# A change to a kernel

A Trainium2 kernel in raw Bass. Each change is traced through the code before it is run; then its result is given, and at the end why.

## The inputs

From the reference program:

~~~python
kernel_name = 'mk_seq_preln_d2_jaxref_r8_c53f82'
~~~

The reference program's inputs, by name, type and shape:

~~~text
L0_attn_x: float32 [2, 1024, 256]
L0_attn_Wq: float32 [256, 256]
L0_attn_Wk: float32 [256, 256]
L0_attn_Wv: float32 [256, 256]
L0_attn_Wo: float32 [256, 256]
L0_ffn_weight: float32 [256, 256]
L0_ffn_gamma: float32 [256]
L0_ffn_beta: float32 [256]
L0_ffn_ln_weight: float32 [256]
L0_ffn_ln_bias: float32 [256]
L1_attn_W_Q: float32 [16, 256, 128]
L1_attn_W_K: float32 [16, 256, 128]
L1_attn_W_V: float32 [16, 256, 128]
L1_attn_W_O: float32 [16, 128, 256]
L1_attn_b_Q: float32 [16, 128]
L1_attn_b_K: float32 [16, 128]
L1_attn_b_V: float32 [16, 128]
L1_attn_b_O: float32 [256]
L1_ffn_gate_weight: float32 [64, 256]
L1_ffn_Wg: float32 [64, 176, 256]
L1_ffn_Wu: float32 [64, 176, 256]
L1_ffn_Wd: float32 [64, 256, 176]
L1_ffn_Sg: float32 [352, 256]
L1_ffn_Su: float32 [352, 256]
L1_ffn_Sd: float32 [256, 352]
~~~

## The kernel

This version passes the check below. Parts that the changes do not touch are left out, as marked.

~~~python
from contextlib import ExitStack
import numpy as np
import concourse.bass as bass
from concourse import mybir
F32 = mybir.dt.float32
F16 = mybir.dt.float16
BF16 = mybir.dt.bfloat16
U32 = mybir.dt.uint32
ALU = mybir.AluOpType
ACT = mybir.ActivationFunctionType
AX = mybir.AxisListType
ds = bass.ds
P = 128
B, S, D = 2, 1024, 256
T = B * S
NT = T // P
BT = S // P
DC = D // P
# ... lines 19 to 23 left out
E, M, C = 64, 176, 96
MH = M // 2
K, NG, TG = 6, 8, 3
GS = E // NG
MS = 352
SM = [(m, min(P, MS - m)) for m in range(0, MS, P)]
NMS = len(SM)
NEG = -1e30
OOB = 65536
ZD = 24
def constants():
# ... lines 35 to 41 left out
    mask = np.where(np.arange(P)[:, None] >= np.arange(P)[None, :], 0.0, NEG).astype(np.float32)
    before = (np.arange(P)[:, None] < np.arange(P)[None, :]).astype(np.float32)
    iota = np.broadcast_to(np.arange(C, dtype=np.float32), (P, C))
    token = np.arange(T, dtype=np.float32).reshape(NT, P).T
    last = np.where(np.arange(P) == C - 1, OOB, -T).astype(np.float32)[:, None]
# ... lines 47 to 51 left out
def build(nc, t_in, out):
    g = Prog()
    with ExitStack() as ctx:
        def sb(name, shape, dt=F32, c=ctx):
            return c.enter_context(nc.sbuf_tensor(name, shape, dt))
        made = {}
        def sem(name):
            if name not in made:
                made[name] = ctx.enter_context(nc.semaphore(name))
            return made[name]
        g.sb, g.sem, g.t = sb, sem, t_in
        g.bank = [ctx.enter_context(nc.psum_tensor(f"bank{i}", [P, 2, 512], F32)) for i in range(4)]
        g.x = sb("x", [P, NT, D])
        g.identf = sb("identf", [P, P])
# ... lines 66 to 119 left out
def norm(nc, g, tag, kind, loads=None, pool_work=None):
# ... lines 121 to 125 left out
    s_kept = g.sem(f"{tag}_stored") if kind == "keep" else None
    with ExitStack() as c:
# ... lines 128 to 130 left out
        tmp = g.sb(f"{tag}_tmp", [P, 2, NT], F32, c)
        xn = g.xn if kind == "keep" else g.sb(f"{tag}_xnb", [P, NT, D], F32, c)
# ... lines 133 to 135 left out
        with nc.Block() as block:
            def evac(eng, p):
                eng.wait_ge(s_tr, N0 // 2 + p + 1)
                for c_ in range(DC):
                    src = g.bank[p % 2][:, 0, c_ * 256:(c_ + 1) * 256]
                    dst = g.xT[:, c_, p * 256:(p + 1) * 256]
# ... lines 142 to 147 left out
                    elif kind == "ffn":
                        ins = eng.activation(dst, src, ACT.Identity, bias=g.lnb[:, c_:c_ + 1],
                                             scale=g.lnw[:, c_:c_ + 1])
# ... lines 151 to 156 left out
                def chained(ins):
                    nonlocal n
                    n += 1
                    ins.then_inc(s_ch, 1)
                    dve.wait_ge(s_ch, n)
# ... lines 162 to 246 left out
def ffn_weights(g, c):
    s_in, s_scale, s_ab, s_all, s_sg = [g.sem(f"fw_{n}") for n in ("in", "scale", "absmax", "all", "sign")]
# ... lines 249 to 251 left out
    def loads(sp):
        sp.dma_start(w[:, :, :], g.t["ffn_w"].rearrange("(c p) n -> p c n", p=P)).then_inc(s_in, 16)
        sp.dma_start(gam[:, :], g.t["gamma"].partition_broadcast(P)).then_inc(s_in, 16)
        sp.dma_start(g.beta[:, :], g.t["beta"].partition_broadcast(P)).then_inc(s_in, 16)
        sp.dma_start(g.lnw[:, :], g.t["ln_w"]).then_inc(s_in, 16)
        sp.dma_start(g.lnb[:, :], g.t["ln_b"]).then_inc(s_in, 16)
        sp.wait_ge(s_in, 80)
# ... lines 259 to 272 left out
def l0_buffers(nc, g, c0, c):
# ... lines 274 to 277 left out
    g.xT = g.sb("xT0", [P, DC, T], F32, c)
    g.w0 = g.sb("wqkv0", [P, DC, 3 * D], F32, c)
    g.rope = g.sb("rope", [P, BT, 2, DH0], F32, c)
    s_in = g.sem("q0_in")
    def loads(sp):
        sp.dma_start(g.w0[:, :, :], g.t["wqkv0"].rearrange("(c p) n -> p c n", p=P)).then_inc(s_in, 16)
        sp.dma_start(g.rope[:, :, :, :], g.t["c_rope"]).then_inc(s_in, 16)
        sp.dma_start(g.wo0[:, :, :], g.t["wo0"].rearrange("(c p) n -> p c n", p=P)).then_inc(s_in, 16)
        sp.wait_ge(s_in, 48)
    return loads
def l0_qkv(nc, g, sign, absmax, all_reduce, scaled):
    w, rope = g.w0, g.rope
    s_mm, s_sw = g.sem("q0_mm"), g.sem("q0_scaled")
    s_rot, s_v, s_add, s_hi, s_lo = [g.sem(f"q0_{n}") for n in ("rot", "v", "add", "hi", "lo")]
    with ExitStack() as c:
        rot = [g.sb(f"rot{i}", [P, 2, 2 * D], F32, c) for i in range(2)]
        with nc.Block() as block:
# ... lines 295 to 343 left out
            def _(pool):
                all_reduce(pool)
                for t in range(NT):
                    pool.wait_ge(s_rot, t + 1)
                    r = rot[t % 2]
                    pool.tensor_tensor(r[:, 0, :], r[:, 0, :], r[:, 1, :], ALU.add).then_inc(s_add, 1)
            @block.scalar
            def _(act):
                sign(act)
                for t in range(NT):
                    act.wait_ge(s_mm, t + 1)
                    hs = slice(t // BT * H, (t // BT + 1) * H)
                    act.activation(g.v0[:, hs, t % BT, :], g.bank[2 + t % 2][:, 0, 0:D].rearrange(
                        "p (h d) -> p h d", d=DH0), ACT.Copy).then_inc(s_v, 1)
                    act.wait_ge(s_add, t + 1)
# ... lines 359 to 362 left out
def l0_attention(nc, g, w_begin, w_split, w_load, w_store):
# ... lines 364 to 381 left out
    ORDER = (0, 7, 1, 6, 2, 5, 3, 4)
    EARLY = 6
    with ExitStack() as c:
# ... lines 385 to 407 left out
        with nc.Block() as block:
            @block.gpsimd
            def _(pool):
# ... lines 411 to 418 left out
                def fetch(m):
# ... lines 420 to 423 left out
                    q, k, done = qh[m % 4], kh[m % 2], w_in[m % 2]
                    for a in range(2):
                        src = g.qk[:, m:m + 1, :, 0, :].rearrange("p o t d -> p (o t) d")
                        pool.tensor_copy(q[:, :, a * 2 * DH0:(a + 1) * 2 * DH0], src).then_inc(done, 1)
                        src = g.qk[:, m:m + 1, :, 1, a * DH0:(a + 1) * DH0].rearrange("p o t d -> p (o t) d")
                        dst = k[:, :, a * 2 * DH0:(a + 1) * 2 * DH0].rearrange("p t (r d) -> p t r d", r=2)
                        pool.tensor_copy(dst, src.unsqueeze(2).to_broadcast([P, BT, 2, DH0])).then_inc(done, 1)
                    pool.memset(q[:, :, MC:MC + 1], 0.0).then_inc(done, 1)
# ... lines 432 to 481 left out
            def max_scores(pe, t, m, s):
# ... lines 483 to 489 left out
                for c4 in range(-(-(i + 1) // 4)):
                    w_ = min(4, i + 1 - 4 * c4) * P
# ... lines 492 to 523 left out
            def _(pe):
                pe.nop().then_inc(pv_ready, 1)
# ... lines 526 to 529 left out
                def step(which, p, n, s, h, k):
# ... lines 531 to 537 left out
                    for c4 in range(-(-width // 512)):
                        w_ = min(512, width - c4 * 512)
# ... lines 540 to 563 left out
            def _(act):
                def zt_copy(q):
                    act.wait_ge(pv_ready, q + 2)
                    act.activation(zts[:, :], zT, ACT.Copy).then_inc(zt_out, 1)
# ... lines 568 to 582 left out
            def _(dve):
# ... lines 584 to 588 left out
                def z_out(q, n0):
# ... lines 590 to 593 left out
                    for h, groups in ((0, range(CH)), *((1, range(j, j + 1)) for j in range(CH))):
                        at = slice(groups[0], groups[-1] + 1)
                        q0 = CH - 1 - groups[0] if h else 0
                        dst = g.zl[:, ds(n0 + h, 1), q0 * 2 * DH0:(q0 + len(groups)) * 2 * DH0].rearrange(
# ... lines 598 to 618 left out
def l1_weights(g, c):
# ... lines 620 to 623 left out
    scale = g.sb("pw_scale", [P, 1], F32, c)
    s_in, s_split, s_set = [g.sem(f"pw_in{i}") for i in range(2)], g.sem("pw_split"), g.sem("pw_set")
# ... lines 626 to 628 left out
    def done(q):
        return 3 * min(q, H) + 2 * max(q - H, 0)
    def begin(pool):
        pool.memset(scale[:, :], float(DH1) ** -0.5).then_inc(s_set, 1)
        pool.wait_ge(s_set, 1)
    def split(pool, q):
        n, at = width(q), done(q)
        pool.wait_ge(s_in[q % 2], 16 * (q // 2 + 1))
        if q < H:
            wq = w[q % 2].rearrange("p (c n) -> p c n", c=DC)[:, :, 0:P]
            pool.tensor_tensor(wq, wq, scale[:, :].unsqueeze(2).to_broadcast([P, DC, P]), ALU.mult).then_inc(s_split, 1)
# ... lines 640 to 647 left out
    def load(sp, q):
        if q >= 2:
            sp.wait_ge(s_split, done(q - 1))
        src = g.t["wqkv1"][q].rearrange("p c n -> p (c n)") if q < H else \
            g.t["wo1"][:, 2 * (q - H):2 * (q - H) + 2, :].rearrange("p h n -> p (h n)")
        sp.dma_start(w[q % 2][:, 0:width(q)], src).then_inc(s_in[q % 2], 16)
    def store(sp, q):
        sp.wait_ge(s_split, done(q + 1))
# ... lines 656 to 659 left out
PSCALE = 32768.0
NCH = 6
def l1_fetch(g, eng, n, par, first):
    sem = g.sem("a1_w_first") if first else g.sem(f"a1_w{par}")
# ... lines 664 to 666 left out
def l1_attention(nc, g, b):
    PREP = {0: 0, 1: 1, 3: 2, 4: 3, 6: 4, 7: 5}
    NBUF = 4
    ORDER = (7, 0, 6, 1, 5, 2, 4, 3)
    blocks = [i + 1 for i in ORDER]
    s_ready, m_ready, e_ready, r_ready, p_hi, p_lo, v_done, g_ready, g_hi, g_lo, z_hi, z_lo, b_ready = \
        [g.sem(f"a1_{n}") for n in ("scores", "max", "exp", "inv", "p_hi", "p_lo", "values", "prep", "prep_hi",
# ... lines 674 to 690 left out
    with ExitStack() as c:
        probs = [g.sb(f"a1{b}_p{i}", [P, max(blocks[i::NBUF]) * P], F32, c) for i in range(NBUF)]
        parts = [g.sb(f"a1{b}_ph{i}", [P, 2 * max(blocks[i::NBUF]) * P], F16, c) for i in range(NBUF)]
        turned = [g.sb(f"a1{b}_pt{i}", [P, 2 * max(blocks[i::NBUF]), P], F16, c) for i in range(NBUF)]
# ... lines 695 to 727 left out
        def prep_hi(act, k, par, n):
# ... lines 729 to 734 left out
            else:
                act.activation(prep_dst(k, par, 0), G_ps[k % 2], ACT.Copy).then_inc(g_hi, 1)
# ... lines 737 to 756 left out
        with nc.Block() as block:
            @block.sync
            def _(sp):
                for n in range(N0, N0 + H):
                    for j in range(BT):
                        w_ = 2 * blocks[j] * P
# ... lines 763 to 765 left out
                        sp.dma_start_transpose(turned[j % NBUF][:, 0:2 * blocks[j], :],
                                               parts[j % NBUF][:, 0:w_]).then_inc(pt_in[j % NBUF], 16)
            @block.gpsimd
            def _(pool):
                def next_weights(n, par):
# ... lines 771 to 774 left out
                    pool.tensor_tensor(g.bias[par][:, :], g.bqk[:, ds(hb, 1), :].rearrange("p o q -> p (o q)"),
                                       g.bscale[:, :], ALU.mult).then_inc(b_ready, 1)
                    l1_fetch(g, pool, hb, par, False)
                def head(eng, n, par, which, more):
                    for j in range(BT):
# ... lines 780 to 782 left out
                        eng.tensor_tensor(rinv[:, par, j:j + 1], rinv[:, par, j:j + 1], g.pscale[:, :],
                                          ALU.mult).then_inc(r_ready, 1)
# ... lines 785 to 792 left out
            def _(pe):
# ... lines 794 to 801 left out
                def scores(eng, n, par, at_start, j):
# ... lines 803 to 809 left out
                    for c4 in range(-(-nb // 4)):
                        w_ = min(4, nb - 4 * c4) * P
# ... lines 812 to 821 left out
                def values(eng, nn, par, j, at_start):
                    slot, half, i = j % NBUF, j // 4, ORDER[j]
                    if j == 0:
                        eng.wait_ge(g_lo, nn * NCH + 6)
                    if j % 4 == 0 and not (at_start and j == 0):
                        eng.wait_ge(z_lo, nn * 2 + half)
                    eng.wait_ge(pt_in[slot], nn * 32 + (16 * half + 16))
# ... lines 829 to 837 left out
                def head(eng, n, par, which):
                    for j in steps(which):
# ... lines 840 to 851 left out
                        if (e := earlier(which, j, LAG)) is not None:
                            jj, before = e
# ... lines 854 to 857 left out
            def _(act):
                for k in range(NCH):
                    prep_hi(act, k, 0, N0)
                def head(eng, n, par, which):
                    for j in steps(which):
                        if (e := earlier(which, j, LAG + 1)) is not None and e[0] in (3, 7):
                            jj, before = e
                            nn = n - 1 if before else n
                            eng.wait_ge(v_done, nn * BT + (jj + 1))
                            eng.activation(z_dst(nn, jj // 4, 0), z_src, ACT.Copy,
                                           scale=1.0 / PSCALE).then_inc(z_hi, 1)
                        if (e := prep_due(which, j)) is not None:
                            k, before = e
                            prep_hi(eng, k, par if before else 1 - par, n if before else n + 1)
                        if j < BT:
# ... lines 873 to 875 left out
                            w_ = blocks[j] * P
# ... lines 877 to 879 left out
                        if (e := earlier(which, j, 1)) is not None:
                            jj, before = e
                            nn, p_ = (n - 1, 1 - par) if before else (n, par)
                            slot, w_ = jj % NBUF, blocks[jj] * P
                            eng.wait_ge(r_ready, nn * BT + (jj + 1))
                            if not (which == "first" and b == 0 and jj < NBUF):
                                eng.wait_ge(pt_in[slot], nn * 32 + 16 * (jj // 4))
                            eng.activation(parts[slot][:, 0:w_], probs[slot][:, 0:w_], ACT.Copy,
                                           scale=rinv[:, p_, jj:jj + 1]).then_inc(p_hi, 1)
                all_heads(act, head)
            @block.vector
            def _(dve):
                def maximum(eng, n, par, j):
                    eng.wait_ge(s_ready, n * BT + (j + 1))
                    eng.tensor_reduce(negm[:, par, j:j + 1], S_ps[j % 4][:, 0:blocks[j] * P],
                                      AX.X, ALU.max, negate=True).then_inc(m_ready, 1)
# ... lines 896 to 898 left out
                def head(eng, n, par, which):
                    for j in steps(which):
                        if (e := earlier(which, j, 1)) is not None:
                            jj, before = e
# ... lines 903 to 905 left out
                        if (e := earlier(which, j, LAG + 1)) is not None and e[0] in (3, 7):
                            jj, before = e
                            nn = n - 1 if before else n
                            half = jj // 4
                            eng.wait_ge(z_hi, nn * 2 + (half + 1))
# ... lines 911 to 917 left out
                        if (e := prep_due(which, j)) is not None:
                            k, before = e
                            prep_lo(eng, k, par if before else 1 - par, n if before else n + 1)
                        if (e := earlier(which, j, 2)) is not None:
                            jj, before = e
                            nn, p_ = (n - 1, 1 - par) if before else (n, par)
                            slot, w_ = jj % NBUF, blocks[jj] * P
                            eng.wait_ge(p_hi, nn * BT + (jj + 1))
                            eng.scalar_tensor_tensor(parts[slot][:, w_:2 * w_], probs[slot][:, 0:w_],
                                                     rinv[:, p_, jj:jj + 1], parts[slot][:, 0:w_],
                                                     ALU.mult, ALU.subtract).then_inc(p_lo, 1)
                all_heads(dve, head)
def proj_out1(nc, g, b):
    PARTS = [(0, 0), (0, 1), (1, 0)]
    s_mm, s_add, s_bo, s_bv, s_c = [g.sem(f"o1_{n}") for n in ("mm", "add", "bo", "bv_part", "const")]
    N0 = b * BT
    with nc.Block() as block:
        @block.tensor
        def _(pe):
# ... lines 937 to 944 left out
            for n in range(BT):
                if n >= 2:
                    pe.wait_ge(s_add, N0 + n - 1)
# ... lines 948 to 954 left out
        def _(dve):
            if b == 0:
# ... lines 957 to 960 left out
                dve.tensor_tensor(g.bo[:, :], g.bank[0][:, 0, 0:D], g.bo[:, :], ALU.add).then_inc(s_c, 1)
            for n in range(BT):
# ... lines 963 to 965 left out
                dve.tensor_tensor(g.x[:, t, :], g.bank[2 + n % 2][:, 0, 0:D], g.x[:, t, :],
                                  ALU.add).then_inc(s_add, 1)
                if n:
                    dve.wait_ge(s_add, N0 + n)
                    dve.bn_stats(g.stats[:, t - 1, :], g.x[:, t - 1, :])
            dve.wait_ge(s_add, N0 + BT)
            dve.bn_stats(g.stats[:, b * BT + BT - 1, :], g.x[:, b * BT + BT - 1, :])
        @block.gpsimd
        def _(pool):
            pool.wait_ge(s_c, 1)
            for n in range(BT):
                pool.tensor_tensor(g.x[:, b * BT + n, :], g.x[:, b * BT + n, :], g.bo[:, :],
                                   ALU.add).then_inc(s_bo, 1)
def proj_out0(nc, g):
    s_t, s_c, s_mm, s_add, s_z = [g.sem(f"o0_{n}") for n in ("turn", "copy", "mm", "add", "z")]
    with ExitStack() as c:
        g.z = g.sb("z0", [P, NT, D], F32, c)
        zT = [g.sb(f"o0_zT{i}", [P, DC, P], F32, c) for i in range(2)]
        with nc.Block() as block:
            @block.tensor
            def _(pe):
                def out(n):
                    pe.wait_ge(s_c, n + 1)
                    if n >= 2:
                        pe.wait_ge(s_add, n - 1)
# ... lines 991 to 1006 left out
            def _(dve):
                def add(n):
                    dve.wait_ge(s_mm, n + 1)
                    dve.tensor_tensor(g.x[:, n, :], g.bank[2 + n % 2][:, 0, 0:D], g.x[:, n, :],
                                      ALU.add).then_inc(s_add, 1)
                def row_stats(n):
                    dve.wait_ge(s_add, n + 1)
# ... lines 1014 to 1028 left out
            def _(act):
                for t in range(NT):
                    b0 = t // BT
                    src = g.zl[:, b0 * H:(b0 + 1) * H, (t % BT) * DH0:(t % BT + 1) * DH0]
                    act.activation(g.z[:, t, :].rearrange("p (h d) -> p h d", d=DH0), src,
                                   ACT.Copy).then_inc(s_z, 1)
def l0_ffn(nc, g):
    s_mm, s_bt, s_add = [g.sem(f"f0_{n}") for n in ("mm", "beta", "add")]
    with nc.Block() as block:
        @block.tensor
        def _(pe):
            for t in range(NT):
                if t >= 4:
                    pe.wait_ge(s_add, t - 3)
# ... lines 1043 to 1047 left out
        def _(pool):
            for t in range(NT):
                pool.tensor_tensor(g.x[:, t, :], g.x[:, t, :], g.beta[:, :], ALU.add).then_inc(s_bt, 1)
        @block.vector
        def _(dve):
            for t in range(NT):
                dve.wait_ge(s_mm, t + 1)
                dve.wait_ge(s_bt, t + 1)
                dve.tensor_tensor(g.x[:, t, :], g.bank[t % 4][:, 0, 0:D], g.x[:, t, :], ALU.add).then_inc(s_add, 1)
                if t:
                    dve.wait_ge(s_add, t)
                    dve.bn_stats(g.stats[:, t - 1, :], g.x[:, t - 1, :])
            dve.wait_ge(s_add, NT)
            dve.bn_stats(g.stats[:, NT - 1, :], g.x[:, NT - 1, :])
def l1_buffers(nc, g, c2):
# ... lines 1063 to 1074 left out
    s_in, s_set, s_wo, b_ready = g.sem("l1_in"), g.sem("l1_set"), g.sem("l1_wo"), g.sem("a1_bias")
    def loads(sp):
        for n in range(2):
            l1_fetch(g, sp, n, n, True)
        sp.dma_start(g.bqk[:, :, :], g.t["b_QK"]).then_inc(s_in, 16)
        sp.dma_start(g.bv[:, :], g.t["b_V"]).then_inc(s_in, 16)
        sp.dma_start(g.bo[:, :], g.t["b_O"].partition_broadcast(P)).then_inc(s_in, 16)
        for a in range(2):
            sp.dma_start(g.wo1p[a].rearrange("p h n -> p (h n)"), g.wo1h[a]).then_inc(s_wo, 16)
        sp.wait_ge(s_wo, 32)
    def scales(pool):
        pool.memset(g.bscale[:, 0:1], float(DH1) ** -0.5).then_inc(s_set, 1)
        pool.memset(g.bscale[:, 1:2], 1.0).then_inc(s_set, 1)
        pool.memset(g.pscale[:, :], PSCALE).then_inc(s_set, 1)
        pool.wait_ge(s_set, 3)
        pool.wait_ge(s_in, 48)
        for n in range(2):
            pool.tensor_tensor(g.bias[n][:, :], g.bqk[:, n, :], g.bscale[:, :], ALU.mult).then_inc(b_ready, 1)
    return loads, scales
XB = 16
XG = 4
XP = 10
def moe(nc, g, out):
    with ExitStack() as c:
        g.xT = g.sb("xT1", [P, DC, T], F32, c)
        g.wk = g.sb("wk", [P, NT, 8], F32, c)
# ... lines 1101 to 1109 stand in the diff
            with ExitStack() as c3:
                router(nc, g, c3)
# ... lines 1112 to 1177 stand in the diff
            for t in range(NT):
                for c_ in range(DC):
                    ins = pe.matmul(logits[:, t, :], g.xT[:, c_, t * P:(t + 1) * P], gate[:, c_, :],
                                    start=(c_ == 0), stop=(c_ == DC - 1))
            ins.then_inc(s_lg, 1)
            pe.wait_ge(s_w, 16 + 16 * NMS)
            def gate_up(n):
                q, m = gu_steps[n]
                m0, w_ = SM[m]
                if n >= 2:
                    pe.wait_ge(s_h, n - 1)
                for half in range(2):
                    for c_ in range(DC):
                        ins = pe.matmul(g.bank[2 + half][0:w_, n % 2, :],
                                        sgu[:, c_, half * MS + m0:half * MS + m0 + w_],
                                        g.xT[:, c_, q * 512:(q + 1) * 512],
                                        start=(c_ == 0), stop=(c_ == DC - 1))
                ins.then_inc(s_gu, 1)
            for n in range(len(gu_steps)):
                gate_up(n)
            pe.wait_ge(s_m, 1)
            for half in range(2):
                pe.matmul(g.bank[1][:, half, :], beforeb[:, :],
                          mask[:, half * 8:half * 8 + 8, :].rearrange("p t e -> p (t e)"), start=True, stop=False)
# ... lines 1202 to 1241 stand in the diff
            act.activation(sc[:, :, :], tmp[:, :, :], ACT.Exp).then_inc(s_ex, 1)
            for n in range(len(gu_steps)):
                act.wait_ge(s_gu, n + 1)
                if n >= 2:
# ... lines 1246 to 1255 stand in the diff
            def chained(ins):
                nonlocal n
# ... lines 1258 to 1266 stand in the diff
                while done < upto:
# ... lines 1268 to 1280 stand in the diff
            dve.tensor_tensor(tmp[:, :, :], logits, mx.unsqueeze(2).to_broadcast([P, NT, E]),
                              ALU.subtract).then_inc(s_ex, 1)
            dve.wait_ge(s_ex, 2)
            chained(dve.tensor_reduce(rs, sc[:, :, :], AX.X, ALU.add))
            chained(dve.reciprocal(rs, rs))
            chained(dve.tensor_tensor(sc[:, :, :], sc[:, :, :], rs.unsqueeze(2).to_broadcast([P, NT, E]), ALU.mult))
            shared(2)
            chained(dve.tensor_reduce(gmx[:, :, :], sc.rearrange("p t (a b) -> p t a b", b=GS), AX.X, ALU.max))
            for t in range(NT):
                ins = dve.max(g8[:, t, :], gmx[:, t, :])
            chained(ins)
            for t in range(NT):
                ins = dve.max_index(gi[:, t, :], g8[:, t, :], gmx[:, t, :])
            chained(ins)
            chained(dve.tensor_copy(gif[:, :, :], gi[:, :, :]))
            gid = iota[:, 0:NG].unsqueeze(1).to_broadcast([P, NT, NG])
            for k in range(TG):
                chained(dve.tensor_tensor(gmask[:, min(k, 1)], gid, gif[:, :, k:k + 1].to_broadcast([P, NT, NG]),
                                          ALU.is_equal))
                if k:
                    chained(dve.tensor_tensor(gmask[:, 0], gmask[:, 0], gmask[:, 1], ALU.add))
            chained(dve.tensor_tensor(msc.rearrange("p t (a b) -> p (t a) b", b=GS),
                                      sc.rearrange("p t (a b) -> p (t a) b", b=GS),
                                      gmask[:, 0].rearrange("p t a -> p (t a)").unsqueeze(2).to_broadcast(
                                          [P, NT * NG, GS]), ALU.mult))
            shared(4)
            for t in range(NT):
                ins = dve.max(g.wk[:, t, :], msc[:, t, :])
            chained(ins)
# ... lines 1310 to 1320 stand in the diff
                shared(7 + k)
            for t in range(NT):
                chained(dve.tensor_tensor(cm[:, t + 1, :], cm[:, t, :], mask[:, t, :], ALU.add))
            dve.nop().then_inc(s_m, 1)
# ... lines 1325 to 1348 stand in the diff
            chained(dve.scalar_tensor_tensor(dtmp[:, 0, :], picked[:, 1, :], float(T), dtmp[:, 0, :],
                                             ALU.mult, ALU.add))
            chained(dve.tensor_scalar(dtmp[:, 1, :], picked[:, 1, :], 0.5, float(OOB), ALU.is_lt, ALU.mult))
# ... lines 1352 to 1369 stand in the diff
    g.wd += [g.sb(f"wd{i}", [MH, 2, D], F32, c) for i in range(XP, XB)]
    rows = [g.sb(f"x_rows{i}", [C, XG, D], F32, c) for i in range(XB // XG)]
    xeT = [g.sb(f"x_T{i}", [P, 2, DC, C], F32, c) for i in range(2)]
    sg = [g.sb(f"x_sg{i}", [MH, 2, C], F32, c) for i in range(2)]
    h = [g.sb(f"x_h{i}", [MH, 2, C], F32, c) for i in range(2)]
    orow = [g.sb(f"x_o{i}", [C, XG, D], F32, c) for i in range(XB // XG)]
    NR = XB // XG
    s_row = [g.sem(f"x_row{i}") for i in range(NR)]
    s_out = [g.sem(f"x_out{i}") for i in range(NR)]
    s_t, s_tc, s_gu, s_sil, s_h, s_dn, s_o = [g.sem(f"x_{n}") for n in ("t", "tc", "gu", "silu", "h", "down", "o")]
# ... lines 1380 to 1385 stand in the diff
            for e in range(XP, XB):
                sp.dma_start(g.wgu[e][:, :, :], g.t["wgu"][e]).then_inc(g.s_wgu[e // 2], 16)
                sp.dma_start(g.wd[e][:, :, :], g.t["wd"][e]).then_inc(g.s_wgu[e // 2], 16)
            with sp.Fori(1, E // XB) as i:
                for s in range(XB):
                    sp.wait_ge(s_dn, i * XB + (s - XB + 3))
                    sp.dma_start(g.wgu[s][:, :, :], g.t["wgu"][ds(i * XB + s, 1), :, :, :].rearrange(
                        "o p c n -> (o p) c n")).then_inc(g.s_wgu[s // 2], 16)
                    sp.dma_start(g.wd[s][:, :, :], g.t["wd"][ds(i * XB + s, 1), :, :, :].rearrange(
                        "o p c n -> (o p) c n")).then_inc(g.s_wgu[s // 2], 16)
        @block.gpsimd
        def _(pool):
            def gather(e):
                pool.indirect_dma_start(out=rows[e % XB // XG][:, e % XG, :], out_offset=None, in_=g.xrows,
                                        in_offset=bass.IndirectOffsetOnAxis(ap=g.src[:, e:e + 1], axis=0),
                                        bounds_check=T - 1, oob_is_err=False).then_inc(s_row[e % XB // XG], 16)
            for e in range(XB):
                gather(e)
            for e in range(E):
                pool.wait_ge(s_o, e + 3)
                pool.indirect_dma_start(out=g.krows, out_offset=bass.IndirectOffsetOnAxis(
                    ap=g.dst[:, e:e + 1], axis=0), in_=orow[e % XB // XG][:, e % XG, :], in_offset=None,
                    bounds_check=K * T - 1, oob_is_err=False).then_inc(s_scat[e % XB // XG], 16)
                if e >= XG and e % XG == 2:
                    done = e // XG - 1
                    pool.wait_ge(s_scat[done % NR], ROWS_IN * (done // NR + 1))
                    pool.nop().then_inc(s_free, 1)
# ... lines 1413 to 1418 left out
        def _(pe):
            def turn_pair(p_num, s):
                if s % XG == 0:
                    pe.wait_ge(s_row[s // XG], p_num * (2 * ROWS_IN // XB) + (ROWS_IN - ROWS_IN * s // XB))
                pe.wait_ge(s_tc, p_num + 1)
                b_ = g.bank[0][:, (s // 2) % 2, :]
                for a in range(2):
                    for c_ in range(DC):
                        o = (a * DC + c_) * C
                        ins = pe.transpose(b_[:, o:o + C], rows[s // XG][:, (s + a) % XG, c_ * P:(c_ + 1) * P],
                                           g.identf[0:C, 0:C])
                ins.then_inc(s_t, 1)
            def gu(e, s, half_e):
                pe.wait_ge(s_tc, half_e + 3)
                pe.wait_ge(g.s_wgu[s // 2], e * (64 // XB) + (64 - 64 // XB * s))
                pe.wait_ge(s_h, e + 1)
                b_ = g.bank[1][0:MH, s % 2, :]
                for m in range(4):
                    for c_ in range(DC):
                        ins = pe.matmul(b_[:, m * C:(m + 1) * C], g.wgu[s][:, c_, m * MH:(m + 1) * MH],
                                        xeT[(s // 2) % 2][:, s % 2, c_, :], start=(c_ == 0), stop=(c_ == DC - 1))
                ins.then_inc(s_gu, 1)
            def down(e, s):
                pe.wait_ge(s_h, e + 3)
                pe.wait_ge(s_o, e + 1)
                for m in range(2):
                    ins = pe.matmul(g.bank[2][0:C, s % 2, 0:D], h[s % 2][:, m, :], g.wd[s][:, m, :],
                                    start=(m == 0), stop=(m == 1))
# ... lines 1447 to 1454 stand in the diff
                        turn_pair(i * (XB // 2) + (s // 2 + 1), (s + 2) % XB)
                    if more or s + 1 < XB:
                        gu(i * XB + (s + 1), (s + 1) % XB, i * (XB // 2) + (s + 1) // 2)
                    down(i * XB + s, s)
# ... lines 1459 to 1466 stand in the diff
                    if s % 2 == 0 and (more or s + 2 < XB):
                        step_turn(i * (XB // 2) + (s // 2 + 1), (s + 2) % XB)
                    if more or s + 1 < XB:
                        step_expert(i * XB + (s + 1), (s + 1) % XB)
                    step_down(i, i * XB + s, s)
            with eng.Fori(0, E // XB - 1) as i:
                one_pass(i, True)
            one_pass(E // XB - 1, False)
        @block.scalar
        def _(act):
            act.nop().then_inc(s_o, 2)
            for i in range(NR):
                act.nop().then_inc(s_out[i], 16)
            act.nop().then_inc(s_free, NR)
            def silu(e, s):
                act.wait_ge(s_gu, e + 5)
                act.wait_ge(s_h, e + 1)
                act.activation(sg[s % 2][:, :, :], g.bank[1][0:MH, s % 2, 0:2 * C].rearrange(
                    "p (m c) -> p m c", c=C), ACT.Silu).then_inc(s_sil, 1)
            def out_rows(i, e, s):
                act.wait_ge(s_dn, e + 3)
                if s % XG == 0:
                    act.wait_ge(s_out[s // XG], i * 16 + 16)
                    act.wait_ge(s_free, i * NR + (s // XG + 1))
                act.activation(orow[s // XG][:, s % XG, :], g.bank[2][0:C, s % 2, 0:D], ACT.Copy).then_inc(s_o, 1)
                if s % XG == XG - 1:
# ... lines 1493 to 1499 stand in the diff
        def _(dve):
            dve.nop().then_inc(s_tc, 2)
            dve.nop().then_inc(s_h, 2)
            def turned(p_num, s):
                dve.wait_ge(s_t, p_num + 1)
                dve.wait_ge(s_gu, p_num * 2 + 2)
                dve.tensor_copy(xeT[(s // 2) % 2].rearrange("p a c n -> p (a c n)"),
                                g.bank[0][:, (s // 2) % 2, 0:2 * DC * C]).then_inc(s_tc, 1)
            def product(e, s):
                dve.wait_ge(s_sil, e + 1)
# ... lines 1510 to 1516 stand in the diff
    last = g.sb("c_last", [E, D], F32, c)
    s_g = [g.sem(f"c_load{i}") for i in range(NB)]
    s_acc, s_st, s_l, s_mm = g.sem("c_acc"), g.sem("c_store"), g.sem("c_last"), g.sem("c_mm")
    ov = out.rearrange("b (n p) d -> p (b n) d", p=P)
    kv = g.krows.rearrange("(k n p) d -> p n k d", n=NT, p=P)
    STEPS = K + 1
    with nc.Block() as block:
        @block.scalar
        def _(act):
            act.dma_start(last[:, :], g.lrows).then_inc(s_l, 16)
            for t in range(NT):
                if t >= NB:
                    act.wait_ge(s_acc, STEPS * ((t - NB) // 2 * 2 + 2))
# ... lines 1530 to 1539 left out
        def _(dve):
            for t0 in range(0, NT, 2):
                for t in (t0, t0 + 1):
                    dve.wait_ge(s_g[t % NB], 16 * (t // NB + 1))
                for k in range(STEPS):
                    for a, t in enumerate((t0, t0 + 1)):
                        if k:
                            dve.wait_ge(s_acc, STEPS * t0 + 2 * k + a - 1)
# ... lines 1548 to 1598 left out
~~~

## The check

Each version is built for the chip and then run in the instruction-level simulator with its race detector on. The run must end, and the outputs must be finite and agree with the reference within bounds. A version can fail by a data race, a semaphore race, a deadlock, NaN or inf, wrong values, a read of memory that it has not written, or a refusal by the build. The simulator fills memory that was never written with NaN and refuses most reads of bytes that still belong to an earlier tile. The race detector takes semaphore waits and drains, with what follows from them, as order. Queue order serves between TensorE's matmuls and transposes, except in the row-tile case below; on another engine it does not order a compute instruction's write after an earlier compute instruction's read, whatever the distance. It also counts as data races, when nothing orders them, two engines on one PSUM bank and 32-partition quadrant, reads included; two matmuls from different row tiles of one tiling mode into one bank and quadrant; and two Pool instructions in which different Q7 cores both read or both write the same 16 partitions, the cores being counted from each operand's start partition. A wait on an engine's compute instruction covers its earlier compute instructions. Most reads of SBUF or PSUM bytes last written under another tensor's name are refused, padding included.

## Change 1, to the kernel above

~~~diff
--- before.py
+++ after.py
@@ -1101,9 +1101,10 @@
         g.src = g.sb("src", [C, E], U32, c)
         g.dst = g.sb("dst", [C, E], U32, c)
         g.wovT = g.sb("wovT", [E, T], F32, c)
+        consts = router_constants(g, c)
         with ExitStack() as c1:
             g.xn = g.sb("xn", [P, NT, D], F32, c)
-            norm(nc, g, "n3", "keep")
+            norm(nc, g, "n3", "keep", consts)
         with ExitStack() as c2:
             g.wgu = [g.sb(f"wgu{i}", [P, DC, 2 * M], F32, c2) for i in range(XP)]
             g.wd = [g.sb(f"wd{i}", [MH, 2, D], F32, c2) for i in range(XP)]
@@ -1112,66 +1113,89 @@
             experts(nc, g, c2)
         with ExitStack() as c4:
             combine(nc, g, c4, out)
+SHARED_AT = {**{t: (3, t // 2, t % 2) for t in range(4)}, **{t: (2, t // 2 - 2, t % 2) for t in range(4, 8)},
+             **{t: (1, t // 2 - 4, t % 2) for t in range(8, 12)}, **{t: (3, t // 2 - 6, t % 2) for t in range(12, 16)}}
+LATE = 12
+def shared_bank(g, t):
+    b_, half, side = SHARED_AT[t]
+    return g.bank[b_][:, half, side * D:(side + 1) * D]
+def shared_down(g, pe, t, hT, t0):
+    for m in range(NMS):
+        w_ = SM[m][1]
+        ins = pe.matmul(shared_bank(g, t), hT[0:w_, m, (t - t0) * P:(t - t0 + 1) * P], g.sd[0:w_, m, :],
+                        start=(m == 0), stop=(m == NMS - 1))
+    return ins
+def router_constants(g, c):
+    g.gate = g.sb("gate", [P, DC, E], F32, c)
+    g.before = g.sb("before", [P, P], F32, c)
+    g.iota = g.sb("iota", [P, C], F32, c)
+    g.token = g.sb("token", [P, NT], F32, c)
+    g.last = g.sb("last", [P, 1], F32, c)
+    g.sd = g.sb("sd", [P, NMS, D], F32, c)
+    g.hL = g.sb("shared_h_late", [P, NMS, T - LATE * P], F32, c)
+    g.sc = g.sb("scores", [P, NT, E], F32, c)
+    g.mask = g.sb("mask", [P, NT, E], BF16, c)
+    g.over = g.sb("over", [P, NT, E], BF16, c)
+    s_in = g.sem("r_in")
+    def loads(sp):
+        sp.dma_start(g.gate[:, :, :], g.t["gate"].rearrange("(c p) n -> p c n", p=P)).then_inc(s_in, 16)
+        sp.dma_start(g.before[:, :], g.t["c_before"]).then_inc(s_in, 16)
+        sp.dma_start(g.iota[:, :], g.t["c_iota"]).then_inc(s_in, 16)
+        sp.dma_start(g.token[:, :], g.t["c_token"]).then_inc(s_in, 16)
+        sp.dma_start(g.last[:, :], g.t["c_last"]).then_inc(s_in, 16)
+    return loads
 def router(nc, g, c):
-    gate = g.sb("gate", [P, DC, E], F32, c)
+    gate, before, iota, token, last, sc, mask, over = g.gate, g.before, g.iota, g.token, g.last, g.sc, g.mask, g.over
+    NEH = 3
     sgu = g.sb("sgu", [P, DC, 2 * MS], F32, c)
-    sd = g.sb("sd", [P, NMS, D], F32, c)
-    before = g.sb("before", [P, P], F32, c)
     beforeb = g.sb("beforeb", [P, P], BF16, c)
     onesb = g.sb("onesb", [P, P], BF16, c)
-    iota = g.sb("iota", [P, C], F32, c)
-    token = g.sb("token", [P, NT], F32, c)
-    last = g.sb("last", [P, 1], F32, c)
+    iotab = g.sb("iotab", [P, C], BF16, c)
     ph = [g.sb(f"at_slot{i}", [P, NT, C], F16, c) for i in range(2)]
-    eh = [g.sb(f"at_expert{i}", [P, NT, 2, E], F16, c) for i in range(2)]
+    eh = [g.sb(f"at_expert{i}", [P, NT, 2, E], F16, c) for i in range(NEH)]
     dtmp = g.sb("d_tmp", [C, 2, E], F32, c)
-    sc = g.sb("scores", [P, NT, E], F32, c)
     msc = g.sb("masked_scores", [P, NT, E], F32, c)
     tmp = g.sb("r_tmp", [P, NT, E], F32, c)
-    slot = g.sb("slot", [P, NT, E], F32, c)
+    tmpb = g.sb("r_tmpb", [P, NT, E], BF16, c)
+    slot = g.sb("slot", [P, NT, E], BF16, c)
     oh = g.sb("onehot", [P, K, NT, E], BF16, c)
-    mask = g.sb("mask", [P, NT, E], BF16, c)
     cm = g.sb("cumulated", [P, NT + 1, E], BF16, c)
     small = g.sb("r_small", [P, 4, NT], F32, c)
     gmx = g.sb("gmx", [P, NT, NG], F32, c)
     g8 = g.sb("g8", [P, NT, 8], F32, c)
     gi = g.sb("gi", [P, NT, 8], U32, c)
     gif = g.sb("gif", [P, NT, 8], F32, c)
+    gib = g.sb("gib", [P, NT, 8], BF16, c)
     gmask = g.sb("gmask", [P, 2, NT, NG], F32, c)
     cnt = g.sb("cnt", [P, E], F32, c)
-    v = g.sb("v", [P, K, NT], F32, c)
-    hT = g.sb("shared_h", [P, NMS, T], F32, c)
+    v = g.sb("v", [P, K, NT], BF16, c)
+    hT = g.sb("shared_h", [P, NMS, LATE * P], F32, c)
     sg = [g.sb(f"shared_g{i}", [P, 512], F32, c) for i in range(2)]
     s_in, s_ch, s_lg, s_ex, s_m, s_pos, s_w = [g.sem(f"r_{n}") for n in
                                               ("in", "chain", "logits", "exp", "mask", "pos", "weights")]
-    s_gu, s_sil, s_h, s_dn, s_add = [g.sem(f"r_{n}") for n in ("gu", "silu", "h", "down", "add")]
-    s_oh, s_eh, s_ph, s_used, s_sel, s_wov, s_wt, s_we = [g.sem(f"r_{n}") for n in
-                                                         ("onehot", "at_expert", "at_slot", "used", "selected",
-                                                          "wov", "wov_turned", "wov_evac")]
+    s_gu, s_sil, s_h = [g.sem(f"r_{n}") for n in ("gu", "silu", "h")]
+    s_oh, s_eh, s_ph, s_used, s_slot = [g.sem(f"r_{n}") for n in
+                                        ("onehot", "at_expert", "at_slot", "used", "slot")]
     g.s_wgu = [g.sem(f"x_wgu{i}") for i in range(XB // 2)]
     picked = g.bank[0][0:C, 1, 0:2 * E].rearrange("p (a e) -> p a e", a=2)
     logits = g.bank[0].rearrange("p a n -> p (a n)").rearrange("p (t e) -> p t e", e=E)
     pos = g.bank[1].rearrange("p a n -> p (a n)").rearrange("p (t e) -> p t e", e=E)
     count = g.bank[0][:, 0, 0:E]
     NQ = T // 512
-    def down_bank(t):
-        return g.bank[2 + t % 2][:, t // 2 % 2, 0:D]
+    def h_place(n):
+        q, m = gu_steps[n]
+        w_ = SM[m][1]
+        return g.hL[0:w_, m, :] if q == NQ - 1 else hT[0:w_, m, q * 512:(q + 1) * 512]
+    gu_steps = [(q, m) for q in range(NQ) for m in range(NMS)]
     with nc.Block() as block:
         @block.sync
         def _(sp):
-            for dst, name in ((gate, "gate"), ):
-                sp.dma_start(dst[:, :, :], g.t[name].rearrange("(c p) n -> p c n", p=P)).then_inc(s_in, 16)
-            sp.dma_start(before[:, :], g.t["c_before"]).then_inc(s_in, 16)
-            sp.dma_start(iota[:, :], g.t["c_iota"]).then_inc(s_in, 16)
-            sp.dma_start(token[:, :], g.t["c_token"]).then_inc(s_in, 16)
-            sp.dma_start(last[:, :], g.t["c_last"]).then_inc(s_in, 16)
             sp.dma_start(sgu[:, :, :], g.t["sgu"]).then_inc(s_w, 16)
             for i, (m, w_) in enumerate(SM):
-                sp.dma_start(sd[0:w_, i, :], g.t["sd"][m:m + w_, :]).then_inc(s_w, 16)
+                sp.dma_start(g.sd[0:w_, i, :], g.t["sd"][m:m + w_, :]).then_inc(s_w, 16)
             for e in range(XP):
                 sp.dma_start(g.wgu[e][:, :, :], g.t["wgu"][e]).then_inc(g.s_wgu[e // 2], 16)
                 sp.dma_start(g.wd[e][:, :, :], g.t["wd"][e]).then_inc(g.s_wgu[e // 2], 16)
-        gu_steps = [(q, m) for q in range(NQ) for m in range(NMS)]
         @block.tensor
         def _(pe):
             pe.wait_ge(s_in, 80)
@@ -1202,40 +1226,20 @@
                 pe.matmul(g.bank[1][:, half, :], onesb[:, :],
                           cm[:, half * 8:half * 8 + 8, :].rearrange("p t e -> p (t e)"), start=False, stop=True)
             pe.matmul(count, onesb[:, :], cm[:, NT, :], start=True, stop=True).then_inc(s_pos, 1)
-            def shared_down(t):
-                if t == 0:
-                    pe.wait_ge(s_h, len(gu_steps))
-                if t >= 4:
-                    pe.wait_ge(s_add, t - 3)
-                for m in range(NMS):
-                    w_ = SM[m][1]
-                    ins = pe.matmul(down_bank(t), hT[0:w_, m, t * P:(t + 1) * P], sd[0:w_, m, :],
-                                    start=(m == 0), stop=(m == NMS - 1))
-                ins.then_inc(s_dn, 1)
-            shared_down(0)
-            shared_down(1)
-            pe.wait_ge(s_wov, 1)
-            for q in range(NQ):
-                if q >= 2:
-                    pe.wait_ge(s_we, q - 1)
-                for j in range(4):
-                    ins = pe.transpose(g.bank[2 + q % 2][0:E, 1, j * P:(j + 1) * P], msc[:, 4 * q + j, :],
-                                       g.identf[:, :])
-                ins.then_inc(s_wt, 1)
+            pe.wait_ge(s_h, len(gu_steps))
+            for t in range(8):
+                shared_down(g, pe, t, hT, 0)
+            pe.wait_ge(s_slot, 1)
             for k in range(K):
-                if k == 0:
-                    pe.wait_ge(s_we, NQ)
-                shared_down(2 * k + 2)
-                shared_down(2 * k + 3)
-                pe.wait_ge(s_eh, 2 * k + 2)
+                if k < LATE - 8:
+                    shared_down(g, pe, 8 + k, hT, 0)
+                pe.wait_ge(s_eh, k + 1)
                 pe.wait_ge(s_ph, k + 1)
                 for t in range(NT):
                     ins = pe.matmul(g.bank[0][0:C, 1, 0:2 * E], ph[k % 2][:, t, :],
-                                    eh[k % 2][:, t, :, :].rearrange("p a e -> p (a e)"),
+                                    eh[k % NEH][:, t, :, :].rearrange("p a e -> p (a e)"),
                                     start=(k == 0 and t == 0), stop=(k == K - 1 and t == NT - 1))
                 ins.then_inc(s_used, 1)
-            for t in range(2 * K + 2, NT):
-                shared_down(t)
         @block.scalar
         def _(act):
             act.wait_ge(s_ex, 1)
@@ -1246,10 +1250,14 @@
                     act.wait_ge(s_h, n - 1)
                 w_ = SM[gu_steps[n][1]][1]
                 act.activation(sg[n % 2][0:w_, :], g.bank[2][0:w_, n % 2, :], ACT.Silu).then_inc(s_sil, 1)
-            for q in range(NQ):
-                act.wait_ge(s_wt, q + 1)
-                act.activation(g.wovT[:, q * 512:(q + 1) * 512], g.bank[2 + q % 2][0:E, 1, :],
-                               ACT.Copy).then_inc(s_we, 1)
+            for k in range(K):
+                act.wait_ge(s_oh, k + 1)
+                if k >= NEH:
+                    act.wait_ge(s_used, k - NEH + 1)
+                act.activation(eh[k % NEH][:, :, 1, :], oh[:, k], ACT.Copy, scale=float(k + 1))
+                for t in range(NT):
+                    ins = act.activation(eh[k % NEH][:, t, 0, :], oh[:, k, t, :], ACT.Copy, scale=token[:, t:t + 1])
+                ins.then_inc(s_eh, 1)
         @block.vector
         def _(dve):
             n = 0
@@ -1258,9 +1266,6 @@
                 n += 1
                 ins.then_inc(s_ch, 1)
                 dve.wait_ge(s_ch, n)
-            def shared_sum(t):
-                dve.wait_ge(s_dn, t + 1)
-                dve.tensor_tensor(g.x[:, t, :], down_bank(t), g.x[:, t, :], ALU.add).then_inc(s_add, 1)
             done = 0
             def shared(upto):
                 nonlocal done
@@ -1268,13 +1273,14 @@
                     q, m = gu_steps[done]
                     dve.wait_ge(s_sil, done + 1)
                     w_ = SM[m][1]
-                    dve.tensor_tensor(hT[0:w_, m, q * 512:(q + 1) * 512], g.bank[3][0:w_, done % 2, :],
+                    dve.tensor_tensor(h_place(done), g.bank[3][0:w_, done % 2, :],
                                       sg[done % 2][0:w_, :], ALU.mult).then_inc(s_h, 1)
                     done += 1
             dve.wait_ge(s_in, 80)
             chained(dve.tensor_copy(beforeb[:, :], before[:, :]))
             chained(dve.memset(onesb[:, :], 1.0))
             chained(dve.memset(cm[:, 0, :], 0.0))
+            chained(dve.tensor_copy(iotab[:, :], iota[:, :]))
             dve.wait_ge(s_lg, 1)
             mx, rs = small[:, 0, :], small[:, 1, :]
             chained(dve.tensor_reduce(mx, logits, AX.X, ALU.max))
@@ -1310,11 +1316,11 @@
             for t in range(NT):
                 ins = dve.max_index(gi[:, t, :], g.wk[:, t, :], msc[:, t, :])
             chained(ins)
-            chained(dve.tensor_copy(gif[:, :, :], gi[:, :, :]))
+            chained(dve.tensor_copy(gib[:, :, :], gi[:, :, :]))
             shared(6)
-            eid = iota[:, 0:E].unsqueeze(1).to_broadcast([P, NT, E])
+            eid = iotab[:, 0:E].unsqueeze(1).to_broadcast([P, NT, E])
             for k in range(K):
-                chained(dve.tensor_tensor(oh[:, k], eid, gif[:, :, k:k + 1].to_broadcast([P, NT, E]), ALU.is_equal))
+                chained(dve.tensor_tensor(oh[:, k], eid, gib[:, :, k:k + 1].to_broadcast([P, NT, E]), ALU.is_equal))
                 dve.nop().then_inc(s_oh, 1)
                 if k:
                     chained(dve.tensor_tensor(mask[:, :, :], oh[:, 0] if k == 1 else mask[:, :, :], oh[:, k], ALU.add))
@@ -1325,24 +1331,20 @@
             shared(len(gu_steps))
             dve.wait_ge(s_pos, 1)
             chained(dve.tensor_scalar(cnt[:, :], count, -1.0, None, ALU.add))
-            chained(dve.scalar_tensor_tensor(msc[:, :, :], pos, C - 1.5, mask[:, :, :], ALU.is_gt, ALU.mult))
-            chained(dve.tensor_tensor(msc[:, :, :], msc[:, :, :], sc[:, :, :], ALU.mult))
-            dve.nop().then_inc(s_wov, 1)
-            chained(dve.tensor_tensor(tmp[:, :, :], pos, cnt[:, :].unsqueeze(1).to_broadcast([P, NT, E]),
+            chained(dve.tensor_tensor(tmpb[:, :, :], pos, cnt[:, :].unsqueeze(1).to_broadcast([P, NT, E]),
                                       ALU.not_equal))
-            chained(dve.tensor_scalar(slot[:, :, :], pos, C - 1.5, float(OOB), ALU.is_gt, ALU.mult))
-            chained(dve.tensor_tensor(tmp[:, :, :], tmp[:, :, :], slot[:, :, :], ALU.mult))
+            chained(dve.tensor_scalar(over[:, :, :], pos, C - 1.5, float(OOB), ALU.is_gt, ALU.mult))
+            chained(dve.tensor_tensor(tmpb[:, :, :], tmpb[:, :, :], over[:, :, :], ALU.mult))
             chained(dve.tensor_scalar(slot[:, :, :], pos, float(C - 1), None, ALU.min))
-            chained(dve.tensor_tensor(slot[:, :, :], slot[:, :, :], tmp[:, :, :], ALU.add))
+            dve.nop().then_inc(s_slot, 1)
+            chained(dve.tensor_tensor(slot[:, :, :], slot[:, :, :], tmpb[:, :, :], ALU.add))
             for k in range(K):
-                chained(dve.tensor_tensor(tmp[:, :, :], slot[:, :, :], oh[:, k], ALU.mult))
-                chained(dve.tensor_reduce(v[:, k, :], tmp[:, :, :], AX.X, ALU.add))
+                chained(dve.tensor_tensor(tmpb[:, :, :], slot[:, :, :], oh[:, k], ALU.mult))
+                chained(dve.tensor_reduce(v[:, k, :], tmpb[:, :, :], AX.X, ALU.max))
                 if k >= 2:
                     dve.wait_ge(s_used, k - 1)
-                dve.tensor_tensor(ph[k % 2][:, :, :], iota[:, :].unsqueeze(1).to_broadcast([P, NT, C]),
+                dve.tensor_tensor(ph[k % 2][:, :, :], iotab[:, :].unsqueeze(1).to_broadcast([P, NT, C]),
                                   v[:, k, :].unsqueeze(2).to_broadcast([P, NT, C]), ALU.is_equal).then_inc(s_ph, 1)
-                shared_sum(2 * k)
-                shared_sum(2 * k + 1)
             dve.wait_ge(s_used, K)
             dve.tensor_copy(g.src[:, :], picked[:, 0, :])
             chained(dve.tensor_copy(dtmp[:, 0, :], picked[:, 0, :]))
@@ -1352,18 +1354,8 @@
             chained(dve.scalar_tensor_tensor(dtmp[:, 0, :], dtmp[:, 1, :], last[0:C, 0:1], dtmp[:, 0, :],
                                              ALU.add, ALU.add))
             chained(dve.tensor_copy(g.dst[:, :], dtmp[:, 0, :]))
-            for t in range(2 * K, NT):
-                shared_sum(t)
         @block.gpsimd
         def _(pool):
-            pool.wait_ge(s_in, 80)
-            for k in range(K):
-                pool.wait_ge(s_oh, k + 1)
-                if k >= 2:
-                    pool.wait_ge(s_used, k - 1)
-                pool.tensor_tensor(eh[k % 2][:, :, 0, :], oh[:, k], token[:, :].unsqueeze(2).to_broadcast(
-                    [P, NT, E]), ALU.mult).then_inc(s_eh, 1)
-                pool.tensor_scalar(eh[k % 2][:, :, 1, :], oh[:, k], float(k + 1), None, ALU.mult).then_inc(s_eh, 1)
             pool.wait_ge(g.s_zero, 16 * ZD)
 def experts(nc, g, c):
     g.wgu += [g.sb(f"wgu{i}", [P, DC, 2 * M], F32, c) for i in range(XP, XB)]
@@ -1380,6 +1372,11 @@
     ROWS_IN = XG * 16
     s_scat = [g.sem(f"x_scatter{i}") for i in range(NR)]
     s_free = g.sem("x_out_free")
+    s_dl, s_add, s_wov, s_wt, s_we = [g.sem(f"r_{n}") for n in
+                                      ("down", "add", "overflow", "wov_turned", "wov_evac")]
+    ADDS = (0, 1, 2, 3, 8, 9, 10, 11, 4, 5, 6, 7, 12, 13, 14, 15)
+    NQ = T // 512
+    wov = g.xT[:, 0, 0:NT * E].rearrange("p (t e) -> p t e", e=E)
     with nc.Block() as block:
         @block.sync
         def _(sp):
@@ -1447,8 +1444,22 @@
                 ins.then_inc(s_dn, 1)
             pe.nop().then_inc(s_gu, 4)
             pe.nop().then_inc(s_dn, 2)
+            for t in range(LATE, NT):
+                if t % 2 == 0:
+                    pe.wait_ge(s_add, t - LATE + 2)
+                shared_down(g, pe, t, g.hL, LATE).then_inc(s_dl, 1)
             turn_pair(0, 0)
+            pe.wait_ge(s_add, LATE)
             gu(0, 0, 0)
+            pe.wait_ge(s_add, NT)
+            pe.wait_ge(s_wov, 2)
+            for q in range(NQ):
+                if q >= 2:
+                    pe.wait_ge(s_we, q - 1)
+                for j in range(4):
+                    ins = pe.transpose(g.bank[3][0:E, q % 2, j * P:(j + 1) * P], wov[:, 4 * q + j, :],
+                                       g.identf[:, :])
+                ins.then_inc(s_wt, 1)
             def one_pass(i, more):
                 for s in range(XB):
                     if s % 2 == 0 and (more or s + 2 < XB):
@@ -1459,8 +1470,9 @@
             with pe.Fori(0, E // XB - 1) as i:
                 one_pass(i, True)
             one_pass(E // XB - 1, False)
-        def walk(eng, step_turn, step_expert, step_down):
+        def walk(eng, step_turn, step_expert, step_down, between):
             step_turn(0, 0)
+            between()
             step_expert(0, 0)
             def one_pass(i, more):
                 for s in range(XB):
@@ -1493,7 +1505,12 @@
                     act.wait_ge(s_o, e + 3)
                     act.dma_start(g.lrows[ds(e - (XG - 1), XG), :].rearrange("(o e) d -> o e d", o=1),
                                   orow[s // XG][C - 1:C, :, :]).then_inc(s_out[s // XG], 16)
-            walk(act, lambda p_num, s: None, silu, out_rows)
+            def turned_overflow():
+                for q in range(NQ):
+                    act.wait_ge(s_wt, q + 1)
+                    act.activation(g.wovT[:, q * 512:(q + 1) * 512], g.bank[3][0:E, q % 2, :],
+                                   ACT.Copy).then_inc(s_we, 1)
+            walk(act, lambda p_num, s: None, silu, out_rows, turned_overflow)
             for i in range(NR):
                 act.wait_ge(s_out[i], 16 * (E // XB) + 16)
         @block.vector
@@ -1510,7 +1527,16 @@
                 dve.wait_ge(s_dn, e + 1)
                 dve.tensor_tensor(h[s % 2][:, :, :], g.bank[1][0:MH, s % 2, 2 * C:4 * C].rearrange(
                     "p (m c) -> p m c", c=C), sg[s % 2][:, :, :], ALU.mult).then_inc(s_h, 1)
-            walk(dve, turned, product, lambda i, e, s: None)
+            def overflow():
+                dve.scalar_tensor_tensor(wov, g.over[:, :, :], 1.0 / OOB, g.mask[:, :, :],
+                                         ALU.mult, ALU.mult).then_inc(s_wov, 1)
+                dve.wait_ge(s_wov, 1)
+                dve.tensor_tensor(wov, wov, g.sc[:, :, :], ALU.mult).then_inc(s_wov, 1)
+            for n, t in enumerate(ADDS):
+                if t >= LATE:
+                    dve.wait_ge(s_dl, t // 2 * 2 - LATE + 2)
+                dve.tensor_tensor(g.x[:, t, :], shared_bank(g, t), g.x[:, t, :], ALU.add).then_inc(s_add, 1)
+            walk(dve, turned, product, lambda i, e, s: None, overflow)
 def combine(nc, g, c, out):
     NB = 8
     rows = [g.sb(f"c_rows{i}", [P, K, D], F32, c) for i in range(NB)]
~~~

### Trace

1. Hunks in order.
   - `moe`: `router_constants` is allocated in `c`, and its `loads` goes to `norm` as the third positional argument.
   - New helpers: `SHARED_AT`, `shared_bank`, `shared_down`, and `router_constants`, which holds gate, before, iota, token, last, sd, hL, sc, mask and over.
   - Router buffers: `eh` has three slots; `tmpb`, `slot`, `v`, `gib` and `iotab` are BF16; `hT` covers 1536 columns.
   - Router PE: shared downs 0..11 into banks 3, 2 and 1; the overflow transposes leave.
   - Router ACT: builds `eh`. Router DVE: bf16 slot chain, max reduce, `s_slot`. Router Pool: the `eh` work leaves.
   - Experts: downs 12..15, the sixteen adds, the overflow product in `g.xT`, and its transposes and evacuation through bank 3.

2. Constants. `loads` posts five DMAs on `r_in`, 80 in total, and does not wait for them. PE and DVE both keep `wait_ge(s_in, 80)` on the same named semaphore. ACT now reads `token` with no such wait of its own. Is that ordered? ACT first waits `s_oh >= 1`, and DVE raises that only after its own wait for 80. The order follows. The body of `norm` that calls `loads` is left out; the parameter exists in its signature. `g.sd` is still loaded in the router, and PE waits `s_w` 16+48=64; rows 96..127 of piece 2 are never read because of `0:w_`.

3. Shapes of the hidden activations. `gu_steps` has 4*3=12 entries. `h_place(0)` is hT columns 0..511, `h_place(8)` is q=2, columns 1024..1535, and `h_place(9..11)` is q=3, all 512 columns of `hL`. Downs 0..11 read hT up to column 1535; downs 12..15 read hL at (t-12)*128, up to 511. Every read is of written columns.

4. Space. The growth in the router is about over 2048, tmpb 2048, eh 4096, gib 256 and iotab 192, less slot 2048 and a little of v: near 6.5 KB. The visible router total is about 188,600 bytes against about 212,800, and experts come to about 178,000. Some allocations are left out, so the total is not exact, but it is not close to the limit.

5. Router PSUM. Does a shared down overwrite something still being read?
   - Downs 0..3 go to bank[3] and 4..7 to bank[2], after `s_h >= 12`. Each product waited `s_sil`, so the ACT reads of bank[2] are finished too.
   - Downs 8..11 write bank[1], which is `pos`. PE first waits `s_slot`. Its nop stands after the chained `min`, the last reader of `pos`, and `chained` waits for completion. The wait closes it.
   - `picked` is in bank[0] half 1; `logits` was read long before and `count` lies in half 0.
   - Two 256-column groups share a 2 KiB bank, each with start. The Trainium skill's PSUM page says start clears bits over the bank, not data. Each group finishes its three matmuls before the next starts, so no partial sum is lost.

6. `eh` on ACT. At k=0, ACT waits `s_oh` 1, writes lane 1 with scale 1.0, then sixteen copies scaled by `token[:, t:t+1]`; the last raises `s_eh`. PE waits `s_eh >= k+1`, and a wait on a compute instruction covers the earlier compute instructions of that engine. At k=3 slot 0 returns: ACT waits `s_used >= 1`, raised by PE after k=0. At k=5 it waits 3, after k=2, the last user of slot 2. Copy with a [P,1] scale is already used with `rinv`. Tokens up to 2047 are exact in F16.

7. Can the router block? PE's gate-ups need `s_h` up to 10; the DVE calls to `shared` rise to 12 in the k loop before `s_m`. ACT's silu loop needs only `s_gu` and `s_h`, then `s_oh`. PE k=0 needs `s_slot`, `s_eh` 1 and `s_ph` 1; DVE's ph at k=2 waits `s_used` 1. ACT at k=3 waits the same value. No cycle forms.

8. Is bf16 precise enough? iota reaches 95, expert ids 63, and `min(pos, 95)` at most 95: all exact. `over` is 0 or 65536, a power of two. 65536+95 rounds in bf16 to 65536, which still matches no iota value. Comparisons with `pos` and `cnt` take fp32 inputs. For v, `oh` has one 1 per row and slots are nonnegative, so max equals the former sum; it also accumulates nothing in low precision. `tmpb` is overwritten per k after the chained reduce, and `over` stays intact.

9. Router to experts. Downs 0..11 carry no increment. Who orders them before the adds? The k=5 matmuls come after down 11 on PE and raise `s_used` to 6; DVE waits `s_used >= K`. The skill's TensorE page has matmuls complete in program order. DVE itself is covered.

10. Late downs. t=12 waits `s_add` 2: ADDS begins 0,1, the readers of bank[3] half 0, and t=12,13 land there. t=14 waits 4, after 2 and 3 in half 1. DVE proceeds with 8..11 and 4..7, then waits `s_dl` 2 for t=12,13 and 4 for 14,15, so both groups of a bank are done before either is read. The halves are separate 2 KiB banks, hence no collision.

11. First expert work. `turn_pair(0, 0)` writes bank[0] half 0, free. `wait_ge(s_add, LATE)`: the first twelve adds are 0..3, 8..11, 4..7, so bank[1] is read before `gu`. `gu` also waits `s_tc` 3 from `turned`, which DVE reaches after all sixteen adds; these need `s_dl` 4, issued by PE before `turn_pair`. No circle. Down, in bank[2], follows `s_add` 16.

12. Overflow. `wov` is `g.xT[:, 0, 0:1024]`, a live tensor of `c`; its last readers, the router gate-ups, are covered by the same `s_used` wait. The first product is over/65536 times mask, giving 0 or 1; DVE waits `s_wov` 1, multiplies by sc in place, and PE waits 2. over, mask and sc live in `c`, were written in the router, and are not overwritten. The value equals the former `msc`.

13. Transposes of q=0,1 go to bank[3] halves 0,1 after `s_add` 16; q=2 waits `s_we` 1, q=3 waits 2. ACT waits `s_wt` q+1 before each copy. ACT's `between` precedes silu 0, PE's transposes precede `one_pass`, and DVE's `overflow` precedes product 0, which needs silu 0. The three orders agree.

14. Removed parts. `s_dn` of the router, Pool's `eh` and the old `s_wov` lose their waits together with their increments; Pool keeps the `s_zero` wait. `gif` remains for the group ids, while `gib` takes the expert ids. Dead lines do not remain.

15. Weighing. No fault was found. The riskiest new access is the write of downs 8..11 over `pos` in bank[1], closed by `pe.wait_ge(s_slot, 1)`; next is bank[3] for 12..15, closed by the `s_add` waits. What remains is hidden: how `norm` calls `loads`, and whether the builder takes a bf16 max reduce. The forecast is a pass.

Verdict before the run: it passes the check (chance of passing: 86 in 100).

### Result

The version passed the check. It also gave the right result on a Trainium2 chip.

## Why change 1 passed

A near version failed with a data race:

~~~text
PsumBankConflict: PSUM bank conflict (core 0): PE WRITE(bank3) and the earlier DVE READ(bank3) both use PSUM bank 6, partitions 0-31, and nothing orders them: the earlier instruction is DVE instruction #1957 and engine PE is only synchronized with DVE instructions through #1956.
Prior Instruction I-12325 : DVE TensorTensor out=[dt.float32@x_set+256:[[4096, 128], [1, 256]]] in=[dt.float32@bank3_set+256:[[1024, 128], [1, 256]], dt.float32@x_set+256:[[4096, 128], [1, 256]]] op=AluOpType.add  update:S[r_add]++1
[cut]
~~~

From that version to this one:

~~~diff
--- before.py
+++ after.py
@@ -1446,5 +1446,6 @@
             pe.nop().then_inc(s_dn, 2)
             for t in range(LATE, NT):
-                pe.wait_ge(s_add, t - LATE + 1)
+                if t % 2 == 0:
+                    pe.wait_ge(s_add, t - LATE + 2)
                 shared_down(g, pe, t, g.hL, LATE).then_inc(s_dl, 1)
             turn_pair(0, 0)
@@ -1534,5 +1535,5 @@
             for n, t in enumerate(ADDS):
                 if t >= LATE:
-                    dve.wait_ge(s_dl, t - LATE + 1)
+                    dve.wait_ge(s_dl, t // 2 * 2 - LATE + 2)
                 dve.tensor_tensor(g.x[:, t, :], shared_bank(g, t), g.x[:, t, :], ALU.add).then_inc(s_add, 1)
             walk(dve, turned, product, lambda i, e, s: None, overflow)
~~~

The place most easily broken is the third use of `g.bank[3]`. `SHARED_AT` puts tokens 0, 1, 12 and 13 in its half 0, and tokens 2, 3, 14 and 15 in its half 1. Two 256-column sides share one 2 KiB bank.

The deciding rule comes from the check's text and the Trainium skill's PSUM page: two engines may not be in one bank and quadrant unordered, even at disjoint columns.

The near version let PE start `t = 12` at `s_add` 1. That covers only the add of token 0. The message names the add at `x_set+256` reading `bank3_set+256`, which is token 1 on side 1, while PE writes bank 6. PE was "only synchronized with DVE instructions through #1956", and the read is #1957.

Here `pe.wait_ge(s_add, t - LATE + 2)` under `if t % 2 == 0` asks 2 before token 12 and 4 before token 14, so both readers of a half are done.

The other line guards the reverse meeting. `t // 2 * 2 - LATE + 2` makes DVE wait `s_dl` 2 before tokens 12 and 13, then 4 before 14 and 15. With the older count, add 12 could read while down 13 writes the same half; the message does not show that pair (not run).

The trace in hindsight. The forecast was right. Step 10 decided it: it treats the halves as banks and finds waits of 2 and 4 in both directions, which are the lines the near version lacks. Recounted: about 6,400 bytes of growth in step 4, printed totals of 188,612 and 178,116, and `s_h` up to 10 in step 7. One detail is false: step 1 calls `consts` the third positional argument of `norm`, but in `norm(nc, g, "n3", "keep", consts)` it is the fifth, which is the place of `loads` in the signature; nothing else in the trace depends on the number. Step 2 rested on the left-out body of `norm` calling `loads`, and step 4 on a sum without the hidden allocations. The pass settles both, and the doubt in step 15 about the builder taking a bf16 max reduce.

To carry over. When two accumulators are packed side by side in one 2 KiB PSUM bank, count the waits per bank rather than per tile: every write by one engine and read by another in that bank and quadrant must be ordered one way or the other, whichever side they touch; here the writer waits for the readers of both sides, and the reader for the writes of both.
